# Start-up clearing moved between engines in the conv and attend stages, with an earlier residual gather in attend

A Trainium2 kernel in raw Bass, reviewed for correctness before it was run.

## The reference

~~~python
import numpy as np
import jax
import jax.numpy as jnp
def _softmax(x, axis=-1):
    return jax.nn.softmax(x, axis=axis)
def _gelu(x):
    return jax.nn.gelu(x, approximate=True)
def _silu(x):
    return jax.nn.silu(x)
def _sigmoid(x):
    return jax.nn.sigmoid(x)
def _layernorm(x, axis=-1, eps=1e-05):
    m = jnp.mean(x, axis=axis, keepdims=True)
    v = jnp.var(x, axis=axis, keepdims=True)
    return (x - m) / jnp.sqrt(v + eps)
def _scatter_add(tgt, idx, src, axis=0):
    return tgt.at[idx].add(src)
def _segment_sum(src, seg, n):
    return jax.ops.segment_sum(src, seg, n)
kernel_name = 'mk_gnn_resnorm_d2_gnn_r64_8e378f'
def setup_inputs(seed: int=0):
    np.random.seed(seed)
    _w = jnp.asarray
    def _rec_inputs():
        import jax
        import jax.numpy as jnp
        _gk = jax.random.key(seed)
        x = -6.985e-05 + 0.9998 * jax.random.normal(jax.random.fold_in(_gk, 1), (10000, 512), jnp.float32)
        _s = jax.random.randint(jax.random.fold_in(_gk, 2), (1250,), 0, 10000, jnp.int32)
        _d = jax.random.randint(jax.random.fold_in(_gk, 3), (1250,), 0, 10000, jnp.int32)
        _loop = jnp.arange(10000, dtype=jnp.int32)
        src = jnp.concatenate([_s, _d, _loop])
        dst = jnp.concatenate([_d, _s, _loop])
        _o = jnp.argsort(dst, stable=True)
        src = src[_o]
        dst = dst[_o]
        return (x, src, dst)
    x, src, dst = _rec_inputs()
    def _L0_gnn_setup():
        import jax, jax.numpy as jnp
        import numpy as np
        B = 32
        MAXN = 32
        HEADS = 8
        DH = 64
        M = 256
        D = 512
        EPS = 1e-05
        KEPS = 1e-06
        def _batchnorm(x, g, b):
            mu = jnp.mean(x, axis=0)
            var = jnp.mean((x - mu) ** 2, axis=0)
            return (x - mu) * jax.lax.rsqrt(var + EPS) * g + b
        def _forward(x, batch, edge_index, norm1_g, norm1_b, norm2_g, norm2_b, W_conv, b_conv, Wq, Wk, Wv, Wo, proj):
            N = x.shape[0]
            E = edge_index.shape[1]
            h = x
            xn = _batchnorm(x, norm1_g, norm1_b)
            msg = xn[edge_index[0]]
            agg = jax.ops.segment_sum(msg, edge_index[1], num_segments=N)
            deg = jax.ops.segment_sum(jnp.ones((E,), x.dtype), edge_index[1], num_segments=N)
            agg = agg / jnp.maximum(deg, 1.0)[:, None]
            conv_out = jax.nn.relu(agg @ W_conv + b_conv)
            counts = jax.ops.segment_sum(jnp.ones((N,), jnp.int32), batch, num_segments=B)
            offsets = jnp.concatenate([jnp.zeros((1,), jnp.int32), jnp.cumsum(counts)[:-1]])
            pos = jnp.arange(N, dtype=jnp.int32) - offsets[batch]
            h_dense = jnp.zeros((B, MAXN, D), x.dtype).at[batch, pos].set(h)
            mask = jnp.zeros((B, MAXN), bool).at[batch, pos].set(True)
            def heads(t, W):
                return (t @ W).reshape(B, MAXN, HEADS, DH).transpose(0, 2, 1, 3)
            q, k, v = (heads(h_dense, Wq), heads(h_dense, Wk), heads(h_dense, Wv))
            scale = DH ** (-0.25)
            def phi(t, is_query):
                t = t * scale
                u = jnp.einsum('bhnd,md->bhnm', t, proj)
                diag = 0.5 * jnp.sum(t * t, axis=-1, keepdims=True)
                if is_query:
                    m_ = jnp.max(u, axis=-1, keepdims=True)
                else:
                    m_ = jnp.max(u, axis=(-2, -1), keepdims=True)
                return jnp.exp(u - diag - jax.lax.stop_gradient(m_)) / np.sqrt(M) + KEPS
            qf = phi(q, True)
            kf = phi(k, False) * mask[:, None, :, None]
            vm = v * mask[:, None, :, None]
            kv = jnp.einsum('bhnm,bhnd->bhmd', kf, vm)
            z = 1.0 / (jnp.einsum('bhnm,bhm->bhn', qf, kf.sum(axis=2)) + KEPS)
            attn = jnp.einsum('bhnm,bhmd->bhnd', qf, kv) * z[..., None]
            attn = attn.transpose(0, 2, 1, 3).reshape(B, MAXN, D) @ Wo
            h_attn = attn[batch, pos]
            return _batchnorm(conv_out + h_attn + h, norm2_g, norm2_b)
        key = jax.random.key(seed)
        ks = jax.random.split(key, 10)
        sizes = 1024 + np.arange(B) * 131 % 1025
        N = int(sizes.sum())
        E = N * 8
        batch = jnp.asarray(np.repeat(np.arange(B), sizes), dtype=jnp.int32)
        edge_index = jax.random.randint(ks[0], (2, E), 0, N, dtype=jnp.int32)
        s = 1.0 / np.sqrt(D)
        return {'x': jax.random.normal(ks[1], (N, D), jnp.float32), 'batch': batch, 'edge_index': edge_index, 'norm1_g': jnp.ones((D,), jnp.float32), 'norm1_b': jnp.zeros((D,), jnp.float32), 'norm2_g': jnp.ones((D,), jnp.float32), 'norm2_b': jnp.zeros((D,), jnp.float32), 'W_conv': jax.random.normal(ks[2], (D, D), jnp.float32) * s, 'b_conv': jnp.zeros((D,), jnp.float32), 'Wq': jax.random.normal(ks[3], (D, D), jnp.float32) * s, 'Wk': jax.random.normal(ks[4], (D, D), jnp.float32) * s, 'Wv': jax.random.normal(ks[5], (D, D), jnp.float32) * s, 'Wo': jax.random.normal(ks[6], (D, D), jnp.float32) * s, 'proj': jax.random.normal(ks[7], (M, DH), jnp.float32)}
    _L0_gnn_all = _L0_gnn_setup()
    _L0_gnn_in = {k: v for k, v in _L0_gnn_all.items() if k in ('norm1_g', 'norm1_b', 'norm2_g', 'norm2_b', 'W_conv', 'b_conv', 'Wq', 'Wk', 'Wv', 'Wo', 'proj')}
    del _L0_gnn_all
    def _L1_gnn_setup():
        import jax, jax.numpy as jnp
        import numpy as np
        NHEAD = 8
        M_NODES = 20000
        D_MODEL = 512
        N_EDGES = 10000
        key = jax.random.key(seed)
        ks = jax.random.split(key, 8)
        sc = 1.0 / np.sqrt(D_MODEL)
        return {'s': jax.random.normal(ks[0], (M_NODES, D_MODEL), dtype=jnp.float32), 'edge_index': jax.random.randint(ks[1], (2, N_EDGES), 0, M_NODES, dtype=jnp.int64), 'Wq': jax.random.normal(ks[2], (D_MODEL, D_MODEL), dtype=jnp.float32) * sc, 'bq': jax.random.normal(ks[3], (D_MODEL,), dtype=jnp.float32) * sc, 'Wkv': jax.random.normal(ks[4], (2 * D_MODEL, D_MODEL), dtype=jnp.float32) * sc, 'bkv': jax.random.normal(ks[5], (2 * D_MODEL,), dtype=jnp.float32) * sc, 'Wo': jax.random.normal(ks[6], (D_MODEL, D_MODEL), dtype=jnp.float32) * sc, 'bo': jax.random.normal(ks[7], (D_MODEL,), dtype=jnp.float32) * sc}
    _L1_gnn_all = _L1_gnn_setup()
    _L1_gnn_in = {k: v for k, v in _L1_gnn_all.items() if k in ('Wq', 'bq', 'Wkv', 'bkv', 'Wo', 'bo')}
    del _L1_gnn_all
    return {'x': x, 'src': src, 'dst': dst, 'L0_gnn_norm1_g': _L0_gnn_in['norm1_g'], 'L0_gnn_norm1_b': _L0_gnn_in['norm1_b'], 'L0_gnn_norm2_g': _L0_gnn_in['norm2_g'], 'L0_gnn_norm2_b': _L0_gnn_in['norm2_b'], 'L0_gnn_W_conv': _L0_gnn_in['W_conv'], 'L0_gnn_b_conv': _L0_gnn_in['b_conv'], 'L0_gnn_Wq': _L0_gnn_in['Wq'], 'L0_gnn_Wk': _L0_gnn_in['Wk'], 'L0_gnn_Wv': _L0_gnn_in['Wv'], 'L0_gnn_Wo': _L0_gnn_in['Wo'], 'L0_gnn_proj': _L0_gnn_in['proj'], 'L1_gnn_Wq': _L1_gnn_in['Wq'], 'L1_gnn_bq': _L1_gnn_in['bq'], 'L1_gnn_Wkv': _L1_gnn_in['Wkv'], 'L1_gnn_bkv': _L1_gnn_in['bkv'], 'L1_gnn_Wo': _L1_gnn_in['Wo'], 'L1_gnn_bo': _L1_gnn_in['bo']}
def reference(x, src, dst, L0_gnn_norm1_g, L0_gnn_norm1_b, L0_gnn_norm2_g, L0_gnn_norm2_b, L0_gnn_W_conv, L0_gnn_b_conv, L0_gnn_Wq, L0_gnn_Wk, L0_gnn_Wv, L0_gnn_Wo, L0_gnn_proj, L1_gnn_Wq, L1_gnn_bq, L1_gnn_Wkv, L1_gnn_bkv, L1_gnn_Wo, L1_gnn_bo):
    import jax
    import jax.numpy as jnp
    def _L0_gnn_ref(x, batch, edge_index, norm1_g, norm1_b, norm2_g, norm2_b, W_conv, b_conv, Wq, Wk, Wv, Wo, proj):
        import jax, jax.numpy as jnp
        import numpy as np
        B = 32
        MAXN = 32
        HEADS = 8
        DH = 64
        M = 256
        D = 512
        EPS = 1e-05
        KEPS = 1e-06
        def _batchnorm(x, g, b):
            mu = jnp.mean(x, axis=0)
            var = jnp.mean((x - mu) ** 2, axis=0)
            return (x - mu) * jax.lax.rsqrt(var + EPS) * g + b
        def _forward(x, batch, edge_index, norm1_g, norm1_b, norm2_g, norm2_b, W_conv, b_conv, Wq, Wk, Wv, Wo, proj):
            N = x.shape[0]
            E = edge_index.shape[1]
            h = x
            xn = _batchnorm(x, norm1_g, norm1_b)
            msg = xn[edge_index[0]]
            agg = jax.ops.segment_sum(msg, edge_index[1], num_segments=N)
            deg = jax.ops.segment_sum(jnp.ones((E,), x.dtype), edge_index[1], num_segments=N)
            agg = agg / jnp.maximum(deg, 1.0)[:, None]
            conv_out = jax.nn.relu(agg @ W_conv + b_conv)
            counts = jax.ops.segment_sum(jnp.ones((N,), jnp.int32), batch, num_segments=B)
            offsets = jnp.concatenate([jnp.zeros((1,), jnp.int32), jnp.cumsum(counts)[:-1]])
            pos = jnp.arange(N, dtype=jnp.int32) - offsets[batch]
            h_dense = jnp.zeros((B, MAXN, D), x.dtype).at[batch, pos].set(h)
            mask = jnp.zeros((B, MAXN), bool).at[batch, pos].set(True)
            def heads(t, W):
                return (t @ W).reshape(B, MAXN, HEADS, DH).transpose(0, 2, 1, 3)
            q, k, v = (heads(h_dense, Wq), heads(h_dense, Wk), heads(h_dense, Wv))
            scale = DH ** (-0.25)
            def phi(t, is_query):
                t = t * scale
                u = jnp.einsum('bhnd,md->bhnm', t, proj)
                diag = 0.5 * jnp.sum(t * t, axis=-1, keepdims=True)
                if is_query:
                    m_ = jnp.max(u, axis=-1, keepdims=True)
                else:
                    m_ = jnp.max(u, axis=(-2, -1), keepdims=True)
                return jnp.exp(u - diag - jax.lax.stop_gradient(m_)) / np.sqrt(M) + KEPS
            qf = phi(q, True)
            kf = phi(k, False) * mask[:, None, :, None]
            vm = v * mask[:, None, :, None]
            kv = jnp.einsum('bhnm,bhnd->bhmd', kf, vm)
            z = 1.0 / (jnp.einsum('bhnm,bhm->bhn', qf, kf.sum(axis=2)) + KEPS)
            attn = jnp.einsum('bhnm,bhmd->bhnd', qf, kv) * z[..., None]
            attn = attn.transpose(0, 2, 1, 3).reshape(B, MAXN, D) @ Wo
            h_attn = attn[batch, pos]
            return _batchnorm(conv_out + h_attn + h, norm2_g, norm2_b)
        return _forward(x, batch, edge_index, norm1_g, norm1_b, norm2_g, norm2_b, W_conv, b_conv, Wq, Wk, Wv, Wo, proj)
    def _L1_gnn_ref(s, edge_index, Wq, bq, Wkv, bkv, Wo, bo):
        import jax, jax.numpy as jnp
        import numpy as np
        NHEAD = 8
        M_NODES = 20000
        D_MODEL = 512
        N_EDGES = 10000
        M, C = s.shape
        H = NHEAD
        Dh = C // H
        scale = 1.0 / np.sqrt(Dh).astype(np.float32)
        q = (s @ Wq.T + bq).reshape(M, H, Dh)
        kv = (s @ Wkv.T + bkv).reshape(M, H, 2 * Dh)
        k, v = (kv[..., :Dh], kv[..., Dh:])
        src, tgt = (edge_index[0], edge_index[1])
        a = jnp.einsum('ehc,ehc->eh', q[tgt], k[src]) * scale
        a_max = jax.ops.segment_max(a, tgt, num_segments=M)
        ex = jnp.exp(a - a_max[tgt])
        denom = jax.ops.segment_sum(ex, tgt, num_segments=M)
        attn = ex / denom[tgt]
        o_msg = attn[..., None] * v[src]
        o = jax.ops.segment_sum(o_msg, tgt, num_segments=M)
        o = o.reshape(M, C)
        return o @ Wo.T + bo
    edge_index = jnp.stack([src, dst])
    batch0 = jnp.zeros((10000,), jnp.int32)
    x = _layernorm(x + _L0_gnn_ref(x, batch0, edge_index, L0_gnn_norm1_g, L0_gnn_norm1_b, L0_gnn_norm2_g, L0_gnn_norm2_b, L0_gnn_W_conv, L0_gnn_b_conv, L0_gnn_Wq, L0_gnn_Wk, L0_gnn_Wv, L0_gnn_Wo, L0_gnn_proj), axis=-1)
    x = _layernorm(x + _L1_gnn_ref(x, edge_index, L1_gnn_Wq, L1_gnn_bq, L1_gnn_Wkv, L1_gnn_bkv, L1_gnn_Wo, L1_gnn_bo), axis=-1)
    return x
_drawn_inputs = setup_inputs
def setup_inputs(seed=0):
    import zlib
    import numpy as np
    out = dict(_drawn_inputs(seed))
    spreads = {'L0_gnn_norm1_g': (1.0, 0.2),
     'L0_gnn_norm1_b': (0.0, 0.368),
     'L0_gnn_norm2_g': (1.0, 0.2),
     'L0_gnn_norm2_b': (0.0, 0.1),
     'L0_gnn_b_conv': (0.0, 0.39)}
    factors = {'L0_gnn_Wq': 8.0,
     'L0_gnn_Wk': 8.0,
     'L0_gnn_Wv': 8.0,
     'L0_gnn_Wo': 8.0,
     'L0_gnn_proj': 8.0,
     'L1_gnn_bq': 8.0}
    for name, (base, spread) in spreads.items():
        noise = np.random.default_rng([zlib.crc32(name.encode()), seed]).standard_normal(out[name].shape)
        drawn = base * np.exp(spread * noise) if base else spread * noise
        out[name] = jnp.asarray(drawn.astype(out[name].dtype))
    for name, factor in factors.items():
        out[name] = (out[name] * factor).astype(out[name].dtype)
    return out
~~~

## The kernel before

This version passed the check below.

Parts that the change does not touch are left out, as marked.

~~~python
from contextlib import ExitStack
import numpy as np
import concourse.bass as bass
from concourse import mybir
F32 = mybir.dt.float32
F32R = mybir.dt.float32r
I32 = mybir.dt.int32
ACT = mybir.ActivationFunctionType
ALU = mybir.AluOpType
AX = mybir.AxisListType
RMAX = bass.bass_isa.ReduceOp.max
P = 128
D = 512
KC = D // P
HEADS = 8
DH = D // HEADS
NF = 256
EPS = 1e-5
KEPS = 1e-6
BIG = 20000.0
FAR = 1e30
class Step:
# ... lines 23 to 35 left out
    def within(self, total):
        return not isinstance(self.n, int) or self.n < total
def steps(engine, total, ring, body, peel_last=1, peel_rings=1):
    rings = (total - peel_last) // ring
    for n in range(ring * peel_rings):
# ... lines 41 to 46 left out
def staged(total, step, parts):
    for part, lag in parts:
        near = step.ahead(lag)
        if step.reaches(-lag) and near.within(total):
            part(near)
def wait_alone(engine, semaphore, value, passed):
    engine.wait_ge(semaphore, value)
    engine.sem_inc(passed, 1)
# ... lines 55 to 64 left out
def wait_all(engine, semaphores, total, ring):
    for n in range(total - len(semaphores), total):
        wait_landed(engine, semaphores, Step(ring, n // ring, n % ring))
def wait_before(engine, semaphore, step, distance):
    if step.reaches(distance):
        engine.wait_ge(semaphore, step.n - distance + 1)
def gnn_program(nc, x, src, dst, g1, b1, g2, b2, w_conv, b_conv, fq, fk, fv, fo, projT,
                wqT, bq, wkvT, bkv, woT, bo, out):
    N = x.shape[0]
    E = src.shape[0]
    TILES = -(-N // P)
    LAST_ROWS = N - (TILES - 1) * P
    EPC = P - 1
    CHUNKS = -(-E // EPC)
    PADDED = CHUNKS * EPC + 2
    NODES = TILES * P
    def rows(step):
        return LAST_ROWS if isinstance(step.n, int) and step.n == TILES - 1 else P
    y_dram = nc.dram_tensor("y_dram", [NODES, D], F32, kind="Internal").ap()
    xb_dram = nc.dram_tensor("xb_dram", [NODES, D], F32, kind="Internal").ap()
    q_dram = nc.dram_tensor("q_dram", [NODES, D], F32, kind="Internal").ap()
    apart_dram = nc.dram_tensor("apart_dram", [CHUNKS, P + 1], F32, kind="Internal").ap()
    kv_dram = nc.dram_tensor("kv_dram", [NODES, 2 * D], F32, kind="Internal").ap()
    dst_f = nc.dram_tensor("dst_f", [1, PADDED], F32, kind="Internal").ap()
    src_f = nc.dram_tensor("src_f", [1, PADDED], F32, kind="Internal").ap()
# ... lines 90 to 98 left out
    with top:
        def tensors(ctx, stage):
            def sb(name, shape, dt=F32):
                return ctx.enter_context(nc.sbuf_tensor(f"{stage}_{name}", shape, dt))
            return sb
        stage_sems = []
        def sem(name):
            stage_sems.append(nc.alloc_semaphore(f"{name}_{nc.next_id()}"))
# ... lines 107 to 110 left out
        bank = [top.enter_context(nc.psum_tensor(f"bank{i}", [P, D], F32)) for i in range(8)]
# ... lines 112 to 233 left out
        with ExitStack() as ctx:
            sb = tensors(ctx, "stats")
            RING = 6
# ... lines 237 to 326 left out
        with ExitStack() as ctx:
            sb = tensors(ctx, "favor")
            R = 32
# ... lines 330 to 360 left out
            TEMPER = float(DH) ** -0.25
# ... lines 362 to 532 left out
        with ExitStack() as ctx:
            sb = tensors(ctx, "conv")
            RING, AHEAD = 6, 5
            LAG = 6
# ... lines 537 to 540 left out
            idx_out = [sb(f"idx_out{i}", [P, 4], I32) for i in range(RING)]
            xg = [sb(f"xg{i}", [P, D]) for i in range(RING)]
            xr = [sb(f"xr{i}", [P, D]) for i in range(3)]
            count = [sb(f"count{i}", [P, 1]) for i in range(RING)]
            inv_count = [sb(f"inv_count{i}", [P, 1]) for i in range(RING)]
            total_T = [sb(f"total_T{i}", [P, D]) for i in range(3)]
            hi = [sb(f"hi{i}", [P, D], F32R) for i in range(3)]
            lo = [sb(f"lo{i}", [P, D], F32R) for i in range(3)]
            pre = [sb(f"pre{i}", [P, D]) for i in range(3)]
            y_row = [sb(f"y_row{i}", [P, D]) for i in range(3)]
            no_carry = sb("no_carry", [P, 1])
            window_loaded, gathered, scattered = sems("window_loaded", RING), sems("gathered", RING), sems("scattered", RING)
            in_indexed, out_indexed, xr_got = sems("in_indexed", RING), sems("out_indexed", RING), sems("xr_got", 3)
            hi_ready, lo_ready, made, biased, row_ready = (sem(n) for n in ("hi_ready", "lo_ready", "made", "biased", "row_ready"))
            cleared, same_ready, first_ready, passed = sem("cleared"), sem("same_ready"), sem("first_ready"), sem("passed")
            summed, counted, carried, inverted, combined = (sem(n) for n in ("summed", "counted", "carried", "inverted", "combined"))
            sums_T = [bank[0], bank[1]]
            counts = [bank[2][:, 0:1], bank[3][:, 0:1]]
            acc = [bank[6], bank[7]]
            def indices(s):
                return edge_index[:, bass.ds(s.n, 1), :].rearrange("p a b -> p (a b)")
            with nc.Block() as block:
                @block.sync
                def _(sp):
                    def load(s):
                        wait_landed_before(sp, gathered, s)
                        sp.dma_start(idx_in[s.slot][:, :], indices(s)).then_inc(in_indexed[s.slot], 16)
                        wait_before(sp, first_ready, s, RING)
                        sp.dma_start(window[s.slot][:, :], window_on_all(dst_f, s)).then_inc(window_loaded[s.slot], 16)
                    def load_out(s):
                        wait_landed_before(sp, scattered, s)
                        sp.dma_start(idx_out[s.slot][:, :], indices(s)).then_inc(out_indexed[s.slot], 16)
                    steps(sp, CHUNKS + LAG, RING, lambda s: staged(CHUNKS, s, ((load, 0), (load_out, -LAG))), peel_last=LAG, peel_rings=2)
                @block.gpsimd
                def _(pool):
                    limit = pool.to_reg(N - 1)
                    def gather(s):
                        wait_before(pool, summed, s, RING)
                        wait_alone(pool, in_indexed[s.slot], landed(s, in_indexed), passed)
                        pool.indirect_dma_start(out=xg[s.slot][:, :], out_offset=None, in_=x,
                                                in_offset=bass.IndirectOffsetOnAxis(ap=idx_in[s.slot][:, 0:1], axis=0),
                                                bounds_check=limit, oob_is_err=False).then_inc(gathered[s.slot], 16)
                    def gather_residual(s):
                        if s.reaches(3):
                            wait_alone(pool, row_ready, s.n - 2, passed)
                        wait_alone(pool, out_indexed[s.slot], landed(s, out_indexed), passed)
                        pool.indirect_dma_start(out=at(xr, s)[:, :], out_offset=None, in_=x,
                                                in_offset=bass.IndirectOffsetOnAxis(ap=idx_out[s.slot][:, 2:3], axis=0),
                                                bounds_check=limit, oob_is_err=False).then_inc(at(xr_got, s), 16)
                    def scatter(s):
                        if s.reaches(1):
                            wait_landed(pool, scattered, s.before())
                        wait_alone(pool, row_ready, s.n + 1, passed)
                        pool.indirect_dma_start(out=y_dram, out_offset=bass.IndirectOffsetOnAxis(ap=idx_out[s.slot][:, 2:3], axis=0),
                                                in_=at(y_row, s)[:, :], in_offset=None,
                                                bounds_check=limit, oob_is_err=False).then_inc(scattered[s.slot], 16)
                    for i in range(RING):
                        pool.memset(xg[i][0:1, :], 0.0).then_inc(cleared, 1)
                        pool.memset(count[i][:, :], 1.0).then_inc(cleared, 1)
                    for i in range(3):
                        pool.memset(xr[i][:, :], 0.0).then_inc(cleared, 1)
                    pool.memset(no_carry[:, :], 0.0).then_inc(cleared, 1)
                    pool.wait_ge(cleared, 2 * RING + 4)
                    for n in range(AHEAD):
                        gather(Step(RING, 0, n))
                    steps(pool, CHUNKS + LAG, RING, lambda s: staged(CHUNKS, s, (
                        (gather, AHEAD), (gather_residual, -2), (scatter, -4))), peel_last=LAG + AHEAD, peel_rings=2)
                    wait_all(pool, scattered, CHUNKS, RING)
                @block.vector
                def _(dve):
                    def compare(s):
                        u = s.slot
                        wait_landed(dve, window_loaded, s)
                        wait_before(dve, counted, s, RING)
                        dve.tensor_scalar(same[u][:, :], window[u][:, ::-1], dst_col[:, bass.ds(s.n, 1)], None, ALU.is_equal).then_inc(same_ready, 1)
                        dve.tensor_scalar(at(same_first, s)[:, :], window[u][:, ::-1], window[u][:, 0:1], None, ALU.is_equal).then_inc(first_ready, 1)
                    def combine(s):
                        wait_before(dve, combined, s, 1)
                        wait_before(dve, lo_ready, s, 3)
                        dve.wait_ge(first_ready, s.n + 1)
                        dve.wait_ge(summed, s.n + 1)
                        for k in range(KC):
                            block_k = slice(k * P, (k + 1) * P)
                            last_sum = at(total_T, s.before())[:, k * P:k * P + 1] if s.reaches(1) else no_carry[:, :]
                            m = dve.scalar_tensor_tensor(at(total_T, s)[:, block_k], at(same_first, s)[:, :], last_sum, at(sums_T, s)[:, block_k], ALU.mult, ALU.add)
                        m.then_inc(combined, 1)
# ... lines 627 to 636 left out
                        dve.tensor_tensor(at(lo, s)[:, :], at(total_T, s)[:, :], at(hi, s)[:, :].bitcast(F32), ALU.subtract).then_inc(lo_ready, 1)
                    def scale_and_shift(s):
                        wait_before(dve, row_ready, s, 3)
                        dve.wait_ge(inverted, s.n + 1)
                        dve.wait_ge(made, s.n + 1)
                        dve.scalar_tensor_tensor(at(pre, s)[:, :], at(acc, s)[:, :], inv_count[s.slot][:, 0:1], conv_shift[:, :], ALU.mult, ALU.add).then_inc(biased, 1)
                    def rectify(s):
                        if s.reaches(3):
                            wait_landed(dve, scattered, s.ahead(-3))
                        wait_landed(dve, xr_got, s)
                        dve.wait_ge(biased, s.n + 1)
                        dve.scalar_tensor_tensor(at(y_row, s)[:, :], at(pre, s)[:, :], 0.0, at(xr, s)[:, :], ALU.max, ALU.add).then_inc(row_ready, 1)
                    dve.wait_ge(cleared, 2 * RING + 4)
                    compare(Step(RING, 0, 0))
                    compare(Step(RING, 0, 1))
                    steps(dve, CHUNKS + LAG, RING, lambda s: staged(CHUNKS, s, (
                        (combine, 0), (scale_and_shift, -3), (compare, 2), (rectify, -3), (invert, 0), (take_lo, 0))), peel_last=LAG + 3, peel_rings=2)
                @block.tensor
                def _(pe):
                    pe.wait_ge(cleared, 2 * RING + 4)
                    def total(s):
                        u = s.slot
                        pe.wait_ge(same_ready, s.n + 1)
                        wait_landed(pe, gathered, s)
                        wait_before(pe, combined, s, 2)
                        for k in range(KC):
                            m = pe.matmul(at(sums_T, s)[:, k * P:(k + 1) * P], xg[u][:, k * P:(k + 1) * P], same[u][:, :], start=True, stop=True)
                        m.then_inc(summed, 1)
                    def count_edges(s):
                        u = s.slot
                        wait_before(pe, inverted, s, 2)
                        if s.reaches(1):
                            pe.wait_ge(carried, s.n)
                        pe.matmul(at(counts, s), same[u][:, :], count[u][:, :], start=True, stop=True).then_inc(counted, 1)
                    def multiply(s):
                        wait_before(pe, biased, s, 2)
                        pe.wait_ge(lo_ready, s.n + 1)
                        product(pe, at(acc, s), at(hi, s), at(lo, s), "conv", P).then_inc(made, 1)
                    steps(pe, CHUNKS + LAG, RING, lambda s: staged(CHUNKS, s, (
                        (total, 0), (count_edges, 0), (multiply, -2))), peel_last=LAG + 3, peel_rings=2)
                @block.scalar
                def _(act):
                    act.wait_ge(cleared, 2 * RING + 4)
                    def carry_count(s):
                        if isinstance(s.n, int) and s.n == CHUNKS - 1:
                            return
                        act.wait_ge(counted, s.n + 1)
                        act.activation(count[s.ahead(1).slot][0:1, :], at(counts, s)[0:1, :], ACT.Copy).then_inc(carried, 1)
                    def copy_hi(s):
                        wait_before(act, made, s, 3)
                        act.wait_ge(combined, s.n + 1)
                        act.activation(at(hi, s)[:, :], at(total_T, s)[:, :], ACT.Copy).then_inc(hi_ready, 1)
                    steps(act, CHUNKS + LAG, RING, lambda s: staged(CHUNKS, s, ((carry_count, 0), (copy_hi, 0))), peel_last=LAG + 3, peel_rings=2)
        next_stage()
        with ExitStack() as ctx:
            sb = tensors(ctx, "sums")
            RING = 6
# ... lines 694 to 696 left out
            y_loaded = sems("y_loaded", RING)
            cleared, sq_cleared, favored = sem("cleared"), sem("sq_cleared"), sem("favored")
            summed, squared, sq_pool, sq_pe = sem("summed"), sem("squared"), sem("sq_pool"), sem("sq_pe")
            def turns_of_half(s):
                return s.j * (RING // 2) + s.slot // 2 + 1
            with nc.Block() as block:
# ... lines 703 to 711 left out
                def _(dve):
                    for half in range(2):
                        dve.memset(y_sum[half][:, :], 0.0).then_inc(cleared, 1)
                    dve.wait_ge(cleared, 2)
                    def add(s):
                        r = rows(s)
# ... lines 718 to 765 left out
        with ExitStack() as ctx:
            sb = tensors(ctx, "qkv")
            RING = 4
            LAG = 3
# ... lines 770 to 807 left out
            with nc.Block() as block:
# ... lines 809 to 832 left out
                def _(pool):
# ... lines 834 to 837 left out
                    def shift_x(s):
# ... lines 839 to 843 left out
                        pool.tensor_tensor(at(xc, s)[0:r, :], at(xc, s)[0:r, :], norm2_add[0:r, :], ALU.add).then_inc(x_shifted, 1)
                    def inverse_root(s):
                        r = rows(s)
                        pool.wait_ge(veps_ready, s.n + 1)
# ... lines 848 to 921 left out
                def _(dve):
# ... lines 923 to 937 left out
                    def residual(s):
# ... lines 939 to 949 left out
                        dve.bn_stats(at(stat, s)[0:r, :], zt[0:r, :]).then_inc(stat_ready, 1)
                        wait_alone(dve, stat_ready, s.n + 1, passed)
                        dve.bn_aggr(mt[0:r, :], at(stat, s)[0:r, :]).then_inc(mv_ready, 1)
                        dve.wait_ge(mv_ready, s.n + 1)
# ... lines 954 to 978 left out
                    def lone_stats(s):
                        r = rows(s)
                        dve.wait_ge(xb_ready, s.n + 1)
                        dve.bn_stats(at(lone_stat, s)[0:r, :], at(xb, s)[0:r, :]).then_inc(lone_stat_ready, 1)
                        wait_alone(dve, lone_stat_ready, s.n + 1, passed)
                        dve.bn_aggr(at(lone_mv, s)[0:r, :], at(lone_stat, s)[0:r, :]).then_inc(lone_mv_ready, 1)
                        dve.wait_ge(lone_mv_ready, s.n + 1)
# ... lines 986 to 991 left out
                    steps(dve, TILES + LAG, RING, lambda s: staged(TILES, s, (
                        (take_lo, 1), (residual, 2), (bias_to_q, 0), (scaled_mean, 2), (lone_stats, -1), (lone_mean, -2), (bias_to_kv, 0))), peel_last=LAG + 3, peel_rings=2)
        next_stage()
        with ExitStack() as ctx:
            sb = tensors(ctx, "attend")
            RING, AHEAD = 6, 5
            LAG = 6
# ... lines 999 to 1002 left out
            idx_out = [sb(f"idx_out{i}", [P, 4], I32) for i in range(RING)]
            qe = [sb(f"qe{i}", [P, D]) for i in range(RING)]
            kve = [sb(f"kve{i}", [P, 2 * D]) for i in range(RING)]
            qk = [sb(f"qk{i}", [P, D]) for i in range(2)]
            score = [sb(f"score{i}", [P, HEADS]) for i in range(RING)]
# ... lines 1008 to 1019 left out
            lo = [sb(f"lo{i}", [P, D], F32R) for i in range(2)]
            xr = [sb(f"xr{i}", [P, D]) for i in range(3)]
            z = [sb(f"z{i}", [P, D]) for i in range(3)]
            squares = sb("squares", [P, D])
            z_sum = [sb(f"z_sum{i}", [P, 1]) for i in range(3)]
            nmean = [sb(f"nmean{i}", [P, 1]) for i in range(3)]
            sq_sum = [sb(f"sq_sum{i}", [P, 1]) for i in range(3)]
            rstd = [sb(f"rstd{i}", [P, 1]) for i in range(3)]
            veps = [sb(f"veps{i}", [P, 1]) for i in range(3)]
            nmr = [sb(f"nmr{i}", [P, 1]) for i in range(3)]
            res = [sb(f"res{i}", [P, D]) for i in range(3)]
            minus_half = sb("minus_half", [P, 1])
            window_loaded, apart_loaded = sems("window_loaded", RING), sems("apart_loaded", RING)
            q_got, kv_got, scattered = sems("q_got", RING), sems("kv_got", RING), sems("scattered", RING)
            in_indexed, out_indexed, xr_got = sems("in_indexed", RING), sems("out_indexed", RING), sems("xr_got", 3)
            turned, hi_ready, lo_ready, made = (sem(n) for n in ("turned", "hi_ready", "lo_ready", "made"))
            z_ready, nmean_ready, squared, veps_ready, rstd_ready, nmr_ready, res_ready = (
                sem(n) for n in ("z_ready", "nmean_ready", "squared", "veps_ready", "rstd_ready", "nmr_ready", "res_ready"))
            (cleared, passed, pe_passed, same_ready, qk_ready, score_ready, score_turned, scoreT_ready, upto_ready, peak_ready,
             below_ready, probT_ready, prob_turned, pv_ready, summed, inverted, o_ready, carried, score_carried) = (sem(n) for n in (
                 "cleared", "passed", "pe_passed", "same_ready", "qk_ready", "score_ready", "score_turned", "scoreT_ready", "upto_ready", "peak_ready",
                 "below_ready", "probT_ready", "prob_turned", "pv_ready", "summed", "inverted", "o_ready", "carried", "score_carried"))
            sums, acc = [bank[0], bank[1]], [bank[2], bank[3]]
            tpose = bank[4]
            den_ps = bank[5][:, 0:HEADS]
            scoreT_ps = bank[6][0:HEADS, 0:P]
            prob_ps = bank[7][:, 0:HEADS]
            SCALE = float(1.0 / np.sqrt(np.float32(DH)))
            def heads(t):
                return t.rearrange("p (h c) -> p h c", h=HEADS)
            def per_head(t):
                return t.rearrange("p (h c) -> p h c", c=1).to_broadcast([P, HEADS, DH])
            def indices(s):
                return edge_index[:, bass.ds(s.n, 1), :].rearrange("p a b -> p (a b)")
            with nc.Block() as block:
                @block.sync
                def _(sp):
                    def load(s):
                        wait_landed_before(sp, q_got, s)
                        wait_landed_before(sp, kv_got, s)
                        sp.dma_start(idx_in[s.slot][:, :], indices(s)).then_inc(in_indexed[s.slot], 16)
                        wait_before(sp, same_ready, s, RING)
                        sp.dma_start(window[s.slot][:, :], window_on_all(dst_f, s)).then_inc(window_loaded[s.slot], 16)
                        wait_before(sp, peak_ready, s, RING)
                        sp.dma_start(apart[s.slot][:, :], apart_dram[bass.ds(s.n, 1), :].to_broadcast([HEADS, P + 1])).then_inc(apart_loaded[s.slot], 16)
                    def load_out(s):
                        wait_landed_before(sp, scattered, s)
                        sp.dma_start(idx_out[s.slot][:, :], indices(s)).then_inc(out_indexed[s.slot], 16)
                    steps(sp, CHUNKS + LAG, RING, lambda s: staged(CHUNKS, s, ((load, 0), (load_out, -LAG))), peel_last=LAG, peel_rings=2)
                @block.gpsimd
                def _(pool):
                    limit = pool.to_reg(N - 1)
                    def gather(s):
                        u = s.slot
                        wait_before(pool, summed, s, RING)
                        wait_alone(pool, in_indexed[u], landed(s, in_indexed), passed)
                        pool.indirect_dma_start(out=qe[u][:, :], out_offset=None, in_=q_dram[0:N, :],
                                                in_offset=bass.IndirectOffsetOnAxis(ap=idx_in[u][:, 1:2], axis=0),
                                                bounds_check=limit, oob_is_err=False).then_inc(q_got[u], 16)
                        pool.indirect_dma_start(out=kve[u][:, :], out_offset=None, in_=kv_dram[0:N, :],
                                                in_offset=bass.IndirectOffsetOnAxis(ap=idx_in[u][:, 0:1], axis=0),
                                                bounds_check=limit, oob_is_err=False).then_inc(kv_got[u], 16)
                    def gather_residual(s):
                        if s.reaches(3):
                            wait_alone(pool, z_ready, s.n - 2, passed)
                        wait_alone(pool, out_indexed[s.slot], landed(s, out_indexed), passed)
                        pool.indirect_dma_start(out=at(xr, s)[:, :], out_offset=None, in_=xb_dram[0:N, :],
                                                in_offset=bass.IndirectOffsetOnAxis(ap=idx_out[s.slot][:, 2:3], axis=0),
                                                bounds_check=limit, oob_is_err=False).then_inc(at(xr_got, s), 16)
                    def inverse_root(s):
                        wait_before(pool, res_ready, s, 3)
                        pool.wait_ge(veps_ready, s.n + 1)
                        pool.tensor_tensor(at(rstd, s)[:, :], at(veps, s)[:, :], minus_half[:, :], ALU.pow).then_inc(rstd_ready, 1)
                        pool.wait_ge(rstd_ready, s.n + 1)
                        pool.tensor_tensor(at(nmr, s)[:, :], at(nmean, s)[:, :], at(rstd, s)[:, :], ALU.mult).then_inc(nmr_ready, 1)
                    def scatter(s):
                        if s.reaches(1):
                            wait_landed(pool, scattered, s.before())
                        wait_alone(pool, res_ready, s.n + 1, passed)
                        pool.indirect_dma_start(out=out, out_offset=bass.IndirectOffsetOnAxis(ap=idx_out[s.slot][:, 2:3], axis=0),
                                                in_=at(res, s)[:, :], in_offset=None,
                                                bounds_check=limit, oob_is_err=False).then_inc(scattered[s.slot], 16)
                    for i in range(RING):
                        pool.memset(qe[i][0:1, :], 0.0).then_inc(cleared, 1)
                        pool.memset(kve[i][0:1, :], 0.0).then_inc(cleared, 1)
                        pool.memset(weight[i][:, :], 1.0).then_inc(cleared, 1)
                    for i in range(3):
                        pool.memset(xr[i][:, :], 0.0).then_inc(cleared, 1)
                    pool.memset(minus_half[:, :], -0.5).then_inc(cleared, 1)
                    pool.wait_ge(cleared, 3 * RING + 4)
                    for n in range(AHEAD):
                        gather(Step(RING, 0, n))
                    steps(pool, CHUNKS + LAG, RING, lambda s: staged(CHUNKS, s, (
                        (gather, AHEAD), (inverse_root, -4), (gather_residual, -2), (scatter, -LAG))), peel_last=LAG + AHEAD, peel_rings=2)
                    wait_all(pool, scattered, CHUNKS, RING)
                @block.vector
                def _(dve):
                    dve.memset(scoreT[0][:, 0:1], -FAR).then_inc(score_carried, 1)
                    def compare(s):
                        u = s.slot
                        wait_landed(dve, window_loaded, s)
                        wait_before(dve, summed, s, RING)
                        dve.tensor_scalar(same[u][:, :], window[u][:, ::-1], dst_col[:, bass.ds(s.n, 1)], None, ALU.is_equal).then_inc(same_ready, 1)
                    def multiply_qk(s):
                        u = s.slot
                        wait_landed(dve, q_got, s)
                        wait_landed(dve, kv_got, s)
                        dve.tensor_tensor(at(qk, s)[:, :], qe[u][:, :], kve[u][:, 0:D], ALU.mult).then_inc(qk_ready, 1)
                    def add_qk(s):
                        u = s.slot
                        wait_before(dve, score_turned, s, RING)
                        dve.wait_ge(qk_ready, s.n + 1)
                        dve.tensor_reduce(score[u][:, :], heads(at(qk, s)[:, :]), AX.X, ALU.add).then_inc(score_ready, 1)
                    def peaks_upto(s):
                        u, ut = s.slot, at(upto, s)
                        dve.wait_ge(scoreT_ready, s.n + 1)
                        dve.wait_ge(score_carried, s.n + 1)
                        wait_landed(dve, apart_loaded, s)
                        dve.tensor_tensor_scan(ut[:, :], apart[u][:, 0:P], scoreT[u][:, :], -FAR, ALU.add, ALU.max).then_inc(upto_ready, 1)
                    def peaks(s):
                        u, ut, pt = s.slot, at(upto, s), at(peakT, s)
                        dve.wait_ge(upto_ready, s.n + 1)
                        dve.tensor_tensor_scan(pt[:, ::-1], apart[u][:, 1:P + 1][:, ::-1], ut[:, ::-1], -FAR, ALU.add, ALU.max).then_inc(peak_ready, 1)
                    def below_peak(s):
                        u, pt, to = s.slot, at(peakT, s), s.ahead(1)
                        wait_before(dve, probT_ready, s, RING)
                        dve.wait_ge(peak_ready, s.n + 1)
                        dve.tensor_tensor(below[u][:, :], scoreT[u][:, :], pt[:, :], ALU.subtract).then_inc(below_ready, 1)
                        dve.tensor_copy(scoreT[to.slot][:, 0:1], pt[:, P - 1:P]).then_inc(score_carried, 1)
                    def values(s):
# ... lines 1150 to 1153 left out
                            dve.wait_ge(carried, s.n)
                        dve.tensor_tensor(prob[u][:, :], prob_ps, weight[u][:, :], ALU.mult)
                        dve.tensor_tensor(heads(at(pv_e, s)[:, :]), heads(kve[u][:, D:2 * D]), per_head(prob_ps), ALU.mult).then_inc(pv_ready, 1)
                    def invert(s):
                        u = s.slot
                        dve.wait_ge(carried, s.n + 1)
                        dve.reciprocal(inv[u][:, :], den[u][:, :]).then_inc(inverted, 1)
                    def normalize(s):
                        u = s.slot
                        wait_before(dve, turned, s, 3)
                        dve.wait_ge(inverted, s.n + 1)
                        dve.tensor_tensor(heads(at(orow, s)[:, :]), heads(at(sums, s)[:, :]), per_head(inv[u][:, :]), ALU.mult).then_inc(o_ready, 1)
                    dve.wait_ge(cleared, 3 * RING + 4)
                    def take_lo(s):
                        dve.wait_ge(hi_ready, s.n + 1)
                        dve.tensor_tensor(at(lo, s)[:, :], tpose[:, :], at(hi, s)[:, :].bitcast(F32), ALU.subtract).then_inc(lo_ready, 1)
                    for n in range(3):
                        for part in (compare, multiply_qk, add_qk):
                            part(Step(RING, 0, n))
                    for n in range(2):
                        for part in (peaks_upto, peaks, below_peak):
                            part(Step(RING, 0, n))
                    def residual(s):
                        wait_before(dve, res_ready, s, 3)
                        wait_landed(dve, xr_got, s)
                        dve.wait_ge(made, s.n + 1)
                        dve.scalar_tensor_tensor(at(z, s)[:, :], at(acc, s)[:, :], 1.0, at(xr, s)[:, :], ALU.mult, ALU.add,
                                                 accum_out=at(z_sum, s)[:, :]).then_inc(z_ready, 1)
                    steps(dve, CHUNKS + LAG, RING, lambda s: staged(CHUNKS, s, (
                        (values, 0), (invert, -1), (residual, -3), (normalize, -1), (peaks_upto, 2), (compare, 3), (peaks, 2),
                        (multiply_qk, 3), (below_peak, 2), (add_qk, 3), (take_lo, -1))), peel_last=LAG + 3, peel_rings=2)
                @block.tensor
                def _(pe):
                    def turn_scores(s):
                        wait_before(pe, scoreT_ready, s, 1)
                        pe.wait_ge(score_ready, s.n + 1)
                        pe.transpose(scoreT_ps, score[s.slot][:, :], identity[:, :]).then_inc(score_turned, 1)
                    def turn_weights(s):
                        wait_before(pe, pv_ready, s, 1)
                        wait_alone(pe, probT_ready, s.n + 1, pe_passed)
                        pe.transpose(prob_ps, probT[s.slot][:, :], identity[0:HEADS, 0:HEADS]).then_inc(prob_turned, 1)
                    def total(s):
# ... lines 1196 to 1203 left out
                        turn_tile(pe, tpose, at(orow, s), P).then_inc(turned, 1)
                    def multiply(s):
                        wait_before(pe, z_ready, s, 2)
                        pe.wait_ge(lo_ready, s.n + 1)
                        product(pe, at(acc, s), at(hi, s), at(lo, s), "o", P).then_inc(made, 1)
                    for n in range(3):
                        turn_scores(Step(RING, 0, n))
                    turn_weights(Step(RING, 0, 0))
                    steps(pe, CHUNKS + LAG, RING, lambda s: staged(CHUNKS, s, (
                        (total, 0), (turn_weights, 1), (turn_rows, -1), (multiply, -2), (turn_scores, 3))), peel_last=LAG + 3, peel_rings=2)
                @block.scalar
                def _(act):
                    act.wait_ge(cleared, 3 * RING + 4)
                    def copy_scores(s):
                        wait_before(act, below_ready, s, RING)
                        act.wait_ge(score_turned, s.n + 1)
                        act.activation(scoreT[s.slot][:, 1:P], scoreT_ps[:, 1:P], ACT.Copy).then_inc(scoreT_ready, 1)
                    def exponent(s):
                        wait_before(act, prob_turned, s, RING)
                        act.wait_ge(below_ready, s.n + 1)
                        act.activation(probT[s.slot][:, :], below[s.slot][:, :], ACT.Exp, scale=SCALE).then_inc(probT_ready, 1)
                    def carry(s):
                        to = s.ahead(1)
                        wait_before(act, inverted, s, RING)
                        act.wait_ge(summed, s.n + 1)
# ... lines 1229 to 1233 left out
                        wait_landed(act, kv_got, to)
                        act.activation(kve[to.slot][0:1, D:2 * D], at(sums, s)[0:1, :], ACT.Copy).then_inc(carried, 1)
                    def copy_hi(s):
                        wait_before(act, made, s, 2)
# ... lines 1238 to 1253 left out
                    for n in range(3):
                        copy_scores(Step(RING, 0, n))
                    for n in range(2):
                        exponent(Step(RING, 0, n))
                    steps(act, CHUNKS + LAG, RING, lambda s: staged(CHUNKS, s, (
                        (carry, 0), (copy_hi, -1), (exponent, 2), (layer_norm, -5), (copy_scores, 3), (variance, -3))), peel_last=LAG + 3, peel_rings=2)
def kernel(**inputs):
    import concourse.bacc as bacc
# ... lines 1262 to 1277 left out
    args = [nc.dram_tensor(k, v.shape, mybir.dt.from_np(v.dtype), kind="ExternalInput").ap() for k, v in arrays.items()]
    out = nc.dram_tensor("out_dram", list(a["x"].shape), F32, kind="ExternalOutput").ap()
# ... lines 1280 to 1283 left out
~~~

## The change

The change lets the first gathers of the conv and attend stages start sooner. VectorE now clears row 0 of the gather buffers, and each prologue gather on GpSimd waits only for its own buffer instead of for every memset of the stage. The GpSimd memsets of `xr` and `minus_half` run after the first gathers have been issued, and the other engines no longer wait for them. In attend the residual gather also moves one trip earlier, so that its latency is hidden better.

~~~diff
--- before.py
+++ after.py
@@ -551,9 +551,9 @@
             no_carry = sb("no_carry", [P, 1])
             window_loaded, gathered, scattered = sems("window_loaded", RING), sems("gathered", RING), sems("scattered", RING)
             in_indexed, out_indexed, xr_got = sems("in_indexed", RING), sems("out_indexed", RING), sems("xr_got", 3)
             hi_ready, lo_ready, made, biased, row_ready = (sem(n) for n in ("hi_ready", "lo_ready", "made", "biased", "row_ready"))
-            cleared, same_ready, first_ready, passed = sem("cleared"), sem("same_ready"), sem("first_ready"), sem("passed")
+            cleared, rows_cleared, xr_cleared, same_ready, first_ready, passed = sem("cleared"), sem("rows_cleared"), sem("xr_cleared"), sem("same_ready"), sem("first_ready"), sem("passed")
             summed, counted, carried, inverted, combined = (sem(n) for n in ("summed", "counted", "carried", "inverted", "combined"))
             sums_T = [bank[0], bank[1]]
             counts = [bank[2][:, 0:1], bank[3][:, 0:1]]
             acc = [bank[6], bank[7]]
@@ -593,17 +593,15 @@
                         wait_alone(pool, row_ready, s.n + 1, passed)
                         pool.indirect_dma_start(out=y_dram, out_offset=bass.IndirectOffsetOnAxis(ap=idx_out[s.slot][:, 2:3], axis=0),
                                                 in_=at(y_row, s)[:, :], in_offset=None,
                                                 bounds_check=limit, oob_is_err=False).then_inc(scattered[s.slot], 16)
-                    for i in range(RING):
-                        pool.memset(xg[i][0:1, :], 0.0).then_inc(cleared, 1)
-                        pool.memset(count[i][:, :], 1.0).then_inc(cleared, 1)
+                    for n in range(AHEAD):
+                        pool.wait_ge(rows_cleared, n + 1)
+                        gather(Step(RING, 0, n))
                     for i in range(3):
-                        pool.memset(xr[i][:, :], 0.0).then_inc(cleared, 1)
-                    pool.memset(no_carry[:, :], 0.0).then_inc(cleared, 1)
-                    pool.wait_ge(cleared, 2 * RING + 4)
-                    for n in range(AHEAD):
-                        gather(Step(RING, 0, n))
+                        pool.memset(xr[i][:, :], 0.0).then_inc(xr_cleared, 1)
+                    pool.wait_ge(xr_cleared, 3)
+                    pool.wait_ge(rows_cleared, RING)
                     steps(pool, CHUNKS + LAG, RING, lambda s: staged(CHUNKS, s, (
                         (gather, AHEAD), (gather_residual, -2), (scatter, -4))), peel_last=LAG + AHEAD, peel_rings=2)
                     wait_all(pool, scattered, CHUNKS, RING)
                 @block.vector
@@ -645,16 +643,21 @@
                             wait_landed(dve, scattered, s.ahead(-3))
                         wait_landed(dve, xr_got, s)
                         dve.wait_ge(biased, s.n + 1)
                         dve.scalar_tensor_tensor(at(y_row, s)[:, :], at(pre, s)[:, :], 0.0, at(xr, s)[:, :], ALU.max, ALU.add).then_inc(row_ready, 1)
-                    dve.wait_ge(cleared, 2 * RING + 4)
+                    for i in range(RING):
+                        dve.memset(xg[i][0:1, :], 0.0).then_inc(rows_cleared, 1)
+                    for i in range(RING):
+                        dve.memset(count[i][:, :], 1.0).then_inc(cleared, 1)
+                    dve.memset(no_carry[:, :], 0.0).then_inc(cleared, 1)
+                    dve.wait_ge(cleared, RING + 1)
                     compare(Step(RING, 0, 0))
                     compare(Step(RING, 0, 1))
                     steps(dve, CHUNKS + LAG, RING, lambda s: staged(CHUNKS, s, (
                         (combine, 0), (scale_and_shift, -3), (compare, 2), (rectify, -3), (invert, 0), (take_lo, 0))), peel_last=LAG + 3, peel_rings=2)
                 @block.tensor
                 def _(pe):
-                    pe.wait_ge(cleared, 2 * RING + 4)
+                    pe.wait_ge(cleared, RING + 1)
                     def total(s):
                         u = s.slot
                         pe.wait_ge(same_ready, s.n + 1)
                         wait_landed(pe, gathered, s)
@@ -675,9 +678,9 @@
                     steps(pe, CHUNKS + LAG, RING, lambda s: staged(CHUNKS, s, (
                         (total, 0), (count_edges, 0), (multiply, -2))), peel_last=LAG + 3, peel_rings=2)
                 @block.scalar
                 def _(act):
-                    act.wait_ge(cleared, 2 * RING + 4)
+                    act.wait_ge(cleared, RING + 1)
                     def carry_count(s):
                         if isinstance(s.n, int) and s.n == CHUNKS - 1:
                             return
                         act.wait_ge(counted, s.n + 1)
@@ -1034,11 +1037,11 @@
             in_indexed, out_indexed, xr_got = sems("in_indexed", RING), sems("out_indexed", RING), sems("xr_got", 3)
             turned, hi_ready, lo_ready, made = (sem(n) for n in ("turned", "hi_ready", "lo_ready", "made"))
             z_ready, nmean_ready, squared, veps_ready, rstd_ready, nmr_ready, res_ready = (
                 sem(n) for n in ("z_ready", "nmean_ready", "squared", "veps_ready", "rstd_ready", "nmr_ready", "res_ready"))
-            (cleared, passed, pe_passed, same_ready, qk_ready, score_ready, score_turned, scoreT_ready, upto_ready, peak_ready,
+            (cleared, rows_cleared, passed, pe_passed, same_ready, qk_ready, score_ready, score_turned, scoreT_ready, upto_ready, peak_ready,
              below_ready, probT_ready, prob_turned, pv_ready, summed, inverted, o_ready, carried, score_carried) = (sem(n) for n in (
-                 "cleared", "passed", "pe_passed", "same_ready", "qk_ready", "score_ready", "score_turned", "scoreT_ready", "upto_ready", "peak_ready",
+                 "cleared", "rows_cleared", "passed", "pe_passed", "same_ready", "qk_ready", "score_ready", "score_turned", "scoreT_ready", "upto_ready", "peak_ready",
                  "below_ready", "probT_ready", "prob_turned", "pv_ready", "summed", "inverted", "o_ready", "carried", "score_carried"))
             sums, acc = [bank[0], bank[1]], [bank[2], bank[3]]
             tpose = bank[4]
             den_ps = bank[5][:, 0:HEADS]
@@ -1099,22 +1102,25 @@
                         pool.indirect_dma_start(out=out, out_offset=bass.IndirectOffsetOnAxis(ap=idx_out[s.slot][:, 2:3], axis=0),
                                                 in_=at(res, s)[:, :], in_offset=None,
                                                 bounds_check=limit, oob_is_err=False).then_inc(scattered[s.slot], 16)
                     for i in range(RING):
-                        pool.memset(qe[i][0:1, :], 0.0).then_inc(cleared, 1)
-                        pool.memset(kve[i][0:1, :], 0.0).then_inc(cleared, 1)
                         pool.memset(weight[i][:, :], 1.0).then_inc(cleared, 1)
+                    for n in range(AHEAD):
+                        pool.wait_ge(rows_cleared, 2 * (n + 1))
+                        gather(Step(RING, 0, n))
                     for i in range(3):
                         pool.memset(xr[i][:, :], 0.0).then_inc(cleared, 1)
                     pool.memset(minus_half[:, :], -0.5).then_inc(cleared, 1)
-                    pool.wait_ge(cleared, 3 * RING + 4)
-                    for n in range(AHEAD):
-                        gather(Step(RING, 0, n))
+                    pool.wait_ge(cleared, RING + 4)
+                    pool.wait_ge(rows_cleared, 2 * RING)
                     steps(pool, CHUNKS + LAG, RING, lambda s: staged(CHUNKS, s, (
-                        (gather, AHEAD), (inverse_root, -4), (gather_residual, -2), (scatter, -LAG))), peel_last=LAG + AHEAD, peel_rings=2)
+                        (gather, AHEAD), (inverse_root, -4), (gather_residual, -1), (scatter, -LAG))), peel_last=LAG + AHEAD, peel_rings=2)
                     wait_all(pool, scattered, CHUNKS, RING)
                 @block.vector
                 def _(dve):
+                    for i in range(RING):
+                        dve.memset(qe[i][0:1, :], 0.0).then_inc(rows_cleared, 1)
+                        dve.memset(kve[i][0:1, :], 0.0).then_inc(rows_cleared, 1)
                     dve.memset(scoreT[0][:, 0:1], -FAR).then_inc(score_carried, 1)
                     def compare(s):
                         u = s.slot
                         wait_landed(dve, window_loaded, s)
@@ -1162,9 +1168,9 @@
                         u = s.slot
                         wait_before(dve, turned, s, 3)
                         dve.wait_ge(inverted, s.n + 1)
                         dve.tensor_tensor(heads(at(orow, s)[:, :]), heads(at(sums, s)[:, :]), per_head(inv[u][:, :]), ALU.mult).then_inc(o_ready, 1)
-                    dve.wait_ge(cleared, 3 * RING + 4)
+                    dve.wait_ge(cleared, RING)
                     def take_lo(s):
                         dve.wait_ge(hi_ready, s.n + 1)
                         dve.tensor_tensor(at(lo, s)[:, :], tpose[:, :], at(hi, s)[:, :].bitcast(F32), ALU.subtract).then_inc(lo_ready, 1)
                     for n in range(3):
@@ -1212,9 +1218,9 @@
                     steps(pe, CHUNKS + LAG, RING, lambda s: staged(CHUNKS, s, (
                         (total, 0), (turn_weights, 1), (turn_rows, -1), (multiply, -2), (turn_scores, 3))), peel_last=LAG + 3, peel_rings=2)
                 @block.scalar
                 def _(act):
-                    act.wait_ge(cleared, 3 * RING + 4)
+                    act.wait_ge(cleared, RING)
                     def copy_scores(s):
                         wait_before(act, below_ready, s, RING)
                         act.wait_ge(score_turned, s.n + 1)
                         act.activation(scoreT[s.slot][:, 1:P], scoreT_ps[:, 1:P], ACT.Copy).then_inc(scoreT_ready, 1)
~~~

## The check

The check is the build for the chip, then a run in the instruction-level simulator with its race detector on. The run must end, and the outputs must be finite and agree with the reference within bounds. The ways it can end:

A. it passes
B. a data race: two accesses to the same memory (SBUF, PSUM or DRAM) that nothing orders, a PSUM bank conflict among them
C. a semaphore race: a wait that different increments can meet, or an increment or clear that is not ordered with a wait and can change what the wait sees
D. deadlock or hang: instructions wait on each other for ever, whether the build finds the cycle, the simulator stops, or the run times out
E. NaN or inf turns up in an output or on the way
F. wrong values: finite, but they differ from the reference by more than the check allows
G. a read of memory that was never written or still holds another tile's data, or an access out of bounds
H. the build refuses the kernel: no space, an operand or instruction that the hardware rules do not allow, or a check of the builder such as low-precision accumulation
I. the chip stops the program with an error

## The review, before the run

**Conv, row 0 of `xg`.** VectorE writes it with `dve.memset(xg[i][0:1, :], 0.0).then_inc(rows_cleared, 1)`. The gather and then TensorE touch it next. `pool.wait_ge(rows_cleared, n + 1)` precedes gather n for n = 0..4, and the increments come from one in-order engine in buffer order. Slot 5 is first gathered at trip 0 of `steps`, behind `pool.wait_ge(rows_cleared, RING)`. TensorE reads only after `wait_landed(pe, gathered, s)`, so the chain memset, GpSimd wait, DMA, TensorE is closed.

**Conv, `count` and `no_carry`.** VectorE makes 6 + 1 increments of `cleared`. VectorE, TensorE and ScalarE all wait for `RING + 1` = 7. GpSimd no longer increments or waits on it. VectorE waits for its own memset of `no_carry` before `combine` reads it.

**Conv, `xr`.** Three GpSimd memsets are followed by `pool.wait_ge(xr_cleared, 3)`, ahead of any `gather_residual`. VectorE reads `xr` after `xr_got`, so it is ordered through GpSimd although it no longer waits for that memset directly.

**Attend, `qe` and `kve`.** VectorE makes 12 increments, alternating `qe`, `kve`. GpSimd waits for `2 * (n + 1)`, so gather n finds both of its rows cleared. Slot 5 is behind `2 * RING`. `multiply_qk` waits for `q_got` and `kv_got`. ScalarE's write of `kve[to.slot][0:1, D:2 * D]` comes after `wait_landed(act, kv_got, to)`.

**Attend, `cleared`.** All increments are by GpSimd in program order: 6 for `weight`, then 3 for `xr`, then 1 for `minus_half`. VectorE and ScalarE wait for 6, which the `weight` memsets alone supply. GpSimd waits for 10 before `inverse_root` or `gather_residual`. A partial count on a one-engine semaphore is the pattern `same_ready` already uses.

**Start-up cycle.** VectorE's row memsets wait for nothing and precede its wait on `cleared`. GpSimd's `weight` memsets precede its wait on `rows_cleared`. No circle arises.

**Place of least trust: `(gather_residual, -1)` in attend.** At GpSimd trip m it handles chunk m-1.
- Reuse of `xr`: the ring is 3, so it overwrites chunk m-4. It waits `z_ready >= m-3`, which is `residual(m-4)` done. `inverse_root(m-4)`, earlier in the same trip, already needs `veps_ready(m-4)`, which is derived from that z.
- VectorE runs `residual(m-4)` at its trip m-1. It needs `xr_got(m-4)`, issued at GpSimd trip m-3, and `made(m-4)` from TensorE trip m-2. Both are earlier.
- `out_indexed(m-1)` comes from sync trip m+5, because `load_out` lags by 6. That trip needs `q_got(m-1)`, `kv_got(m-1)`, `same_ready(m-1)` and `peak_ready(m-1)`. All of these precede `summed(m-1)`, for which `gather(m+5)` has already waited.
- `load_out(m-1)` also needs `scattered(m-7)`. That scatter is issued at GpSimd trip m-1, one trip before, so the wait can be met. A lag of 0 would instead need the scatter of chunk m-6, which comes later in the same trip, and would hang. The margin is exactly one trip.
- `scatter(m-7)` needs `layer_norm(m-7)` at ScalarE trip m-2. That needs `inverse_root(m-7)` at GpSimd trip m-3 and `exponent(m)`. The latter needs VectorE trip m-2, whose `residual(m-5)` needs GpSimd trip m-4. No dependency returns to trip m.
- Ends: chunk 0 is handled at trip 1 and needs sync trip 6. The last chunk is handled at trip CHUNKS and needs sync trip CHUNKS+5, the last one. Both exist.
- `idx_out` slots: chunks m-1 and m-6 differ by 5 mod 6. A slot is refilled only after its scatter landed.

**Rest.** The tuple unpackings match (6 and 20 names). Conv gains two semaphores and attend gains one. The visible attend names come to about 76, far below the 256 the Trainium skill's overview page gives. Memset values, shapes and dtypes are unchanged, so numerics and initial contents stay as before. ScalarE's layer-norm code is not shown, but it would break only if it read `xr` or `minus_half` without an order through GpSimd.

Chances: A 91%, B 3%, C 1.5%, D 2.5%, E 0.5%, F 0.5%, G 0.5%, H 0.4%, I 0.1%.
Forecast: A

## The result

The version passed the check.

## Which parts matter

Each of these was run through the same check:

- the change without its part at lines 597 to 649 (from `for i in range(RING):`) of the kernel before: passed the check
- the change without its part at lines 1109 to 1117 (from `pool.wait_ge(cleared, 3 * RING + 4)`) of the kernel before: deadlocked ("DeadlockException: Deadlock detected! / simulate(): machine quiescent with 19 timeline(s) still parked — deadlock: /   core 0 I-5673: parked on SemWait { wait: SyncWait { sync_type: semaphore, id: 112, ant_name: Some("q_got0_5587"), wait_mode: sem_ge_imm, wait_value: Some(16), wait_reg: None }, receive_overhead_ns: 0 }")

## Why

Each moved clear still has a semaphore between its writer and its first user, and the counts fit the memsets that feed them.

**Row clears in attend.** VectorE makes twelve increments with `then_inc(rows_cleared, 1)`, `qe` then `kve` for each buffer, before any wait of its own. GpSimd's `pool.wait_ge(rows_cleared, 2 * (n + 1))` stands before prologue gather n, so gather 0 needs 2 increments and gather 4 needs 10. Slot 5 is first gathered inside `steps`, behind `pool.wait_ge(rows_cleared, 2 * RING)`, which is 12.

The second run shows how much rests on this pairing. The part at lines 1109 to 1117 holds VectorE's row memsets, GpSimd's two new waits just before `steps`, the removal of the old wait for 22 and the old prologue gathers, and the new lag of -1. With that part left out, the prologue gathers behind `rows_cleared` remain, but nothing shown increments that semaphore. In GpSimd's code order the weight memsets come first, then the wait for 2, then gather 0, whose `.then_inc(q_got[u], 16)` is the first increment of `q_got[0]`. GpSimd stops at the wait, so the gather is never issued.

Any engine that needs `q_got[0]` at 16 then parks. VectorE does so in `multiply_qk` for chunk 0, and sync should do so when `load` returns to slot 0. The printed line names `q_got0`, so it shows a victim; the cause lies one wait upstream. Had GpSimd passed there, the restored `pool.wait_ge(cleared, 3 * RING + 4)` would want 22 where only 10 increments remain.

**Partial count on `cleared` in attend.** GpSimd makes 6 + 3 + 1 = 10 increments. VectorE and ScalarE wait for 6, which means the weights only because the weight memsets come first. Moving the `xr` memsets ahead of them would let the first six increments include three for `xr`, with three weights still unwritten (not run). VectorE reads `xr` after `xr_got`, whose gather GpSimd issues after its wait for 10.

**Conv.** The part at lines 597 to 649 can be left out and the check still passes. In that mix GpSimd makes 16 increments of `cleared` and VectorE waits for all of them, while TensorE and ScalarE wait for only 7. They are still ordered: TensorE needs `same_ready`, which VectorE raises after its full wait, and ScalarE needs `counted` from TensorE. In the full change the same chain holds, with seven VectorE increments against three waits for 7.

**`(gather_residual, -1)` in attend.** At GpSimd trip m it handles chunk m-1 and needs `out_indexed` from sync's trip m+5. That load waits for the scatter of chunk m-7, which GpSimd issued at trip m-1. The ring of three `xr` buffers is guarded by `wait_alone(pool, z_ready, s.n - 2, passed)`, so chunk m-4 has been consumed. A lag of 0 would need the scatter of chunk m-6, which stands later in the same trip, and by the code it would hang (not run).

**What stays open.** No run isolates the lag: the run that restored -2 also removed the row memsets. The pass of the whole version and the pass of the run without lines 597 to 649, which kept -1 in attend, speak for it. The body of `layer_norm` is left out above, so its place in that chain rests on the pass.

## On a chip

The pass does not show that the earlier gathers save time on a chip. The SBUF page of the Trainium skill says that DMAs issued from GpSimd can wait for descriptors while VectorE holds the shared port pair in a 2-port mode, and the change lets gathers start while VectorE is still setting up. Nothing shown measures this.

## The review in hindsight

The review forecast a pass, and the version passed. The deciding step for the start-up was counting each new wait against its increments: 12 on `rows_cleared`, 10 on `cleared` with 6 supplied by the weights alone, and 7 in conv. Its line "VectorE's row memsets wait for nothing and precede its wait on `cleared`" shows that those memsets are reached, and the run without them, which also changed other lines, deadlocked.

The trip count for `(gather_residual, -1)` was the hardest part and was done as far as the printed code allows, since the body of `layer_norm` is left out. It found the one-trip margin against the scatter of chunk m-7 and checked both ends of the loop. No run confirms that margin on its own, since the lag was never tested alone.

## What to carry to other kernels

When initial clears move to another engine, pair every new wait with the increments that feed it, and check that the clearing engine reaches them before any wait that depends on the waiter. Waits and their increments have to move together: in the run that kept the waits before the prologue gathers and dropped the memsets, the kernel deadlocked. The message printed there named a semaphore downstream, so go from the named semaphore to its producer and ask what that producer waits for.
